# A change to a kernel

A Trainium2 kernel in Tile for eight cores. Each change is traced through the code before it is run; then its result is given, and at the end why.

## The inputs

From the reference program:

~~~python
kernel_name = 'mk_xattn_ffn_d1_seqx_r4_ace7ac'
~~~

The reference program's inputs, by name, type and shape, before any split over the cores:

~~~text
x: bfloat16 [64, 128, 256]
ctx_768: bfloat16 [64, 128, 192]
L0_xattn_Wq: bfloat16 [256, 1024]
L0_xattn_Wkv: bfloat16 [192, 2048]
L0_xattn_Wproj: bfloat16 [1024, 256]
L0_xattn_bproj: bfloat16 [256]
L0_ffn_gate_w: bfloat16 [8, 256]
L0_ffn_expert_w: bfloat16 [8, 256, 256]
L0_ffn_expert_b: bfloat16 [8, 256]
L0_ffn_combine_w: bfloat16 [256, 256]
~~~

## The kernel

This version passes the check below.

~~~python
from concourse import mybir, bass
from concourse.libnrt import PhysicalAddress, get_dma_mask_from_physical, logical_to_physical_core_id
from concourse.masks import make_identity
F32 = mybir.dt.float32
BF16 = mybir.dt.bfloat16
U32 = mybir.dt.uint32
ACTF = mybir.ActivationFunctionType
ALU = mybir.AluOpType
ET = mybir.EngineType
P = 128
NB = 8
C = 256
CTX = 192
H = 16
DK = 64
HD = H * DK
E = 8
EPS = 1e-5
KD = (0, 4, 2, 5, 4, 5, 4, 3)
SB = (3, 5)
SCALE = DK ** -0.5
CH = ((0, 2), (2, 4), (4, 5), (5, 6), (6, 7), (7, 8))
NCH = len(CH)
AHEAD = 150
GUARD_LO = 2.0 ** -60
GUARD_HI = 2.0 ** 60
ALL = [list(range(8))]
SHARD = ("core_a", "core_b", "hbm")
def input_shard_spec():
    return {
        "x": (SHARD, None, None),
        "ctx_768": (SHARD, None, None),
        "L0_ffn_expert_w": (SHARD, None, None),
        "L0_ffn_expert_b": (SHARD, None),
    }
def kernel(tc, ins, outs):
    nc = tc.nc
    out = outs[0]
    with (
        tc.sbuf_pool(name="const", bufs=1) as cp,
        tc.sbuf_pool(name="work", bufs=2) as wp,
        tc.psum_pool(name="ps", bufs=2) as pp,
    ):
        recv = cp.tile([P, 7, NB, C], BF16, name="recv")
        ewT = cp.tile([P, E, 2 * C], BF16, name="ewT")
        body(tc, nc, cp, wp, pp, recv, ewT, ins, out)
def body(tc, nc, cp, wp, pp, recv, ewT, ins, out):
    V, S, G, T = nc.vector, nc.scalar, nc.gpsimd, nc.tensor
    x, y = ins["x"], ins["ctx_768"]
    wq, wkv = ins["L0_xattn_Wq"], ins["L0_xattn_Wkv"]
    wproj, bproj = ins["L0_xattn_Wproj"], ins["L0_xattn_bproj"]
    gw, ew = ins["L0_ffn_gate_w"], ins["L0_ffn_expert_w"]
    eb, cw = ins["L0_ffn_expert_b"], ins["L0_ffn_combine_w"]
    def pS(name):
        return pp.tile([P, 1024], F32, name=name, tag="pS")
    def pf(name):
        return pp.tile([P, 512], F32, name=name, tag="pf", bufs=3)
    def pt(name):
        return pp.tile([P, 1024], BF16, name=name, tag="pt", bufs=1)
    y_sb = cp.tile([P, NB, CTX], BF16, name="y_sb")
    yl_sb = cp.tile([P, NB, P], BF16, name="yl_sb")
    x_sb = cp.tile([P, NB, C], BF16, name="x_sb")
    wq_sb = cp.tile([P, 2, HD], BF16, name="wq_sb")
    wkv_sb = cp.tile([P, 2, 2 * HD], BF16, name="wkv_sb")
    wp_sb = cp.tile([P, 8, C], BF16, name="wp_sb")
    bp_sb = cp.tile([P, C], BF16, name="bp_sb")
    ew_sb = cp.tile([P, 2, C], BF16, name="ew_sb")
    eb_sb = cp.tile([P, 2], BF16, name="eb_sb")
    gw_sb = cp.tile([E, C], BF16, name="gw_sb")
    cw_sb = cp.tile([P, 2, C], BF16, name="cw_sb")
    yv = y.rearrange("b p c -> (b p) c").rearrange("(g p j) c -> g p j c", g=2, j=4)
    def by_batch(o):
        return o.rearrange("p (b j i) -> p j b i", b=4, j=4)
    def by_slot(i):
        return i.rearrange("p (j b i) -> p j b i", j=4, b=4)
    with tc.high_priority():
        nc.sync.dma_start(out=y_sb[:, 0:4, :], in_=yv[0])
        nc.sync.dma_start(out=wkv_sb[:, 0, 0:HD], in_=wkv[0:P, 0:HD])
        nc.sync.dma_start(out=x_sb[:, 0:4, :], in_=x[0:4].rearrange("b p c -> p b c"))
        nc.sync.dma_start(out=wkv_sb[0:64, 1, 0:512], in_=wkv[P:CTX, 0:512])
        nc.sync.dma_start(out=wkv_sb[64:P, 1, 512:HD], in_=wkv[P:CTX, 512:HD])
        nc.sync.dma_start(out=wq_sb[:], in_=wq.rearrange("(k p) n -> p k n", p=P))
        nc.sync.dma_start(out=wkv_sb[:, 0, HD:], in_=wkv[0:P, HD:])
        for u in range(2):
            us = slice(HD + u * 512, HD + (u + 1) * 512)
            nc.sync.dma_start(out=wkv_sb[64 * u:64 * u + 64, 1, us], in_=wkv[P:CTX, us])
        nc.sync.dma_start(out=x_sb[:, 4:8, :], in_=x[4:8].rearrange("b p c -> p b c"))
        nc.sync.dma_start(out=y_sb[:, 4:8, :], in_=yv[1])
        nc.sync.dma_start(out=wp_sb[:], in_=wproj.rearrange("(k p) n -> p k n", p=P))
        nc.sync.dma_start(out=bp_sb[:], in_=bproj.rearrange("(o n) -> o n", o=1).to_broadcast([P, C]))
        nc.sync.dma_start(out=ew_sb[:], in_=ew[0].rearrange("(k p) h -> p k h", p=P))
        with nc.allow_non_contiguous_dma(reason="small bias"):
            nc.sync.dma_start(out=eb_sb[:], in_=eb[0].rearrange("(k p) -> p k", p=P))
        nc.sync.dma_start(out=gw_sb[:], in_=gw[:, :])
        nc.sync.dma_start(out=cw_sb[:], in_=cw.rearrange("(k p) h -> p k h", p=P))
    S.preload_act_table_set("natural_log_exp_and_others")
    ident = cp.tile([P, P], BF16, name="ident")
    make_identity(nc, ident[:])
    warm = cp.tile([P, 512], BF16, name="warm")
    V.memset(warm[:], 0.0)
    ones = cp.tile([P, 1], BF16, name="ones")
    V.memset(ones[:], 1.0)
    iota8 = cp.tile([P, 1, E], F32, name="iota8")
    G.iota(iota8[:, 0, :], pattern=[[1, E]], base=0, channel_multiplier=0, allow_small_or_imprecise_dtypes=True)
    magic = cp.tile([P, 4], U32, name="magic")
    V.memset(magic[:], 0x5F3759E0)
    v_sb = cp.tile([P, NB, H, DK + 1], BF16, name="v_sb")
    G.memset(v_sb[:, :, :, DK:DK + 1], 1.0)
    st = cp.tile([P, NB, 6], F32, name="st")
    mv = cp.tile([P, NB, 2], F32, name="mv")
    rstd = cp.tile([P, NB], F32, name="rstd")
    xn = cp.tile([P, NB, C], BF16, name="xn")
    xb = cp.tile([P, NB, C], F32, name="xb")
    xnT = cp.tile([P, 2, NB * P], BF16, name="xnT")
    yT = cp.tile([P, 2, NB * P], BF16, name="yT")
    qT = cp.tile([P, 8, NB * P], BF16, name="qT")
    kT = cp.tile([P, 8, NB * P], BF16, name="kT")
    cwT = cp.tile([P, 2, C], BF16, name="cwT")
    gwT = cp.tile([P, 2, E], BF16, name="gwT")
    ewm = cp.tile([P, 2 * C], BF16, name="ewm")
    x1 = cp.tile([P, NB, C], F32, name="x1")
    hT = cp.tile([P, 2, NB * P], BF16, name="hT")
    wgt = cp.tile([P, NB, E], F32, name="wgt")
    o_sb = cp.tile([P, NB, C], BF16, name="o_sb")
    mv2 = cp.tile([P, NB, 2], F32, name="mv2")
    r2 = cp.tile([P, NB], F32, name="r2")
    hn = cp.tile([P, NB, C], BF16, name="hn")
    G.memset(hn[:, :, 255:256], 1.0)
    diag = cp.tile([P, NB, E, P], BF16, name="diag")
    rcp = cp.tile([P, NB, H], F32, name="rcp")
    def evac(eng, o, i):
        if eng == "S":
            S.copy(o, i)
        else:
            V.tensor_copy(out=o, in_=i)
    def warmup(n):
        ps = pS("warm")
        for i in range(n):
            T.matmul(ps[:, 0:512], lhsT=warm[:, 0:P], rhs=warm[:], start=True, stop=True)
    def ln1_stats(b0, n):
        s = slice(b0, b0 + n)
        for b in range(b0, b0 + n):
            V.bn_stats(out=st[:, b, :], in_=x_sb[:, b, :])
        for b in range(b0, b0 + n):
            V.bn_aggr(out=mv[:, b, :], in_=st[:, b, :])
        V.tensor_scalar_add(rstd[:, s], mv[:, s, 1], EPS)
    def ln1_rstd(b0, n):
        s = slice(b0, b0 + n)
        S.activation(rstd[:, s], rstd[:, s], ACTF.Ln)
        S.activation(rstd[:, s], rstd[:, s], ACTF.Exp, scale=-0.5)
    def ln1_norm(g):
        for b in range(4 * g, 4 * g + 4):
            V.tensor_scalar(xn[:, b, :], x_sb[:, b, :], mv[:, b, 0:1], rstd[:, b:b + 1],
                            op0=ALU.subtract, op1=ALU.mult)
            G.tensor_tensor(out=xb[:, b, :], in0=x_sb[:, b, :], in1=bp_sb[:], op=ALU.add)
    def y_dup(g):
        s = slice(4 * g, 4 * g + 4)
        V.tensor_copy(out=yl_sb[:, s, :].rearrange("p b (o c) -> p b o c", o=2),
                      in_=y_sb[:, s, P:CTX].rearrange("p b (o c) -> p b o c", o=1).to_broadcast([P, 4, 2, 64]))
    def block(src, b, k):
        if src is y_sb and k:
            return yl_sb[:, b, :]
        return src[:, b, k * P:(k + 1) * P]
    def tr(src, dst, g, eng):
        ps = pt("tp")
        for k in range(2):
            for j in range(4):
                T.transpose(ps[:, (k * 4 + j) * P:(k * 4 + j + 1) * P], block(src, g * 4 + j, k), ident[:])
        cols = slice(g * 512, (g + 1) * 512)
        if src is y_sb:
            for k in range(2):
                evac(eng, by_batch(dst[:, k, cols]), by_slot(ps[:, k * 512:(k + 1) * 512]))
        else:
            evac(eng, dst[:, :, cols], ps[:].rearrange("p (k n) -> p k n", k=2))
    def tr_y0():
        pk = [pS("yk")[:].bitcast(BF16)[:, 0:512], pt("yk")[:, 0:512]]
        y_dup(0)
        for k in range(2):
            for j in range(4):
                T.transpose(pk[k][:, j * P:(j + 1) * P], block(y_sb, j, k), ident[:])
        V.tensor_copy(out=by_batch(yT[:, 0, 0:512]), in_=by_slot(pk[0]))
        S.copy(by_batch(yT[:, 1, 0:512]), by_slot(pk[1]))
    k0s = {}
    def k_first(ta, tb):
        ts = (ta, ta + 4, tb, tb + 4)
        if ta == 0:
            tiles = [pf("fk")[:], pf("fk")[:], pf("fk")[:], pt("fk")[:].bitcast(F32)]
        else:
            tiles = [ps[:, c:c + 512] for ps in (pS("fk"), pS("fk")) for c in (0, 512)]
        k0s.update(zip(ts, tiles))
        for t, ps in zip(ts, tiles):
            T.matmul(ps, lhsT=wkv_sb[:, 0, t * P:(t + 1) * P], rhs=yT[:, 0, 0:512], start=True, stop=False)
        for t in (tb, ta):
            for u in range(2):
                rows = slice(64 * u, 64 * u + 64)
                c0 = (t + 4 * u) * P
                T.matmul(k0s[t + 4 * u], lhsT=wkv_sb[rows, 1, c0:c0 + P], rhs=yT[rows, 1, 0:512],
                         start=False, stop=True)
    def k_evac(t, eng):
        evac(eng, kT[:, t, 0:512], k0s[t])
    def f_qk(which, g, t, eng):
        w, src, dst = (wq_sb, xnT, qT) if which == "q" else (wkv_sb, yT, kT)
        ns = slice(g * 512, (g + 1) * 512)
        ps = pf("f" + which)
        for k in range(2):
            T.matmul(ps[:], lhsT=w[:, k, t * P:(t + 1) * P], rhs=src[:, k, ns], start=k == 0, stop=k == 1)
        evac(eng, dst[:, t, ns], ps[:])
    vps = {}
    def v_left(b):
        vps[b] = [pf("fv"), pf("fv")]
        for u in range(2):
            rows = slice(64 * u, 64 * u + 64)
            T.matmul(vps[b][u][:], lhsT=yT[rows, 1, b * P:(b + 1) * P],
                     rhs=wkv_sb[rows, 1, HD + u * 512: HD + (u + 1) * 512], start=True, stop=False)
    def v_main(b, engs):
        for u, ps in enumerate(vps.pop(b)):
            T.matmul(ps[:], lhsT=yT[:, 0, b * P:(b + 1) * P],
                     rhs=wkv_sb[:, 0, HD + u * 512: HD + (u + 1) * 512], start=False, stop=True)
            evac(engs[u], v_sb[:, b, 8 * u:8 * u + 8, 0:DK], ps[:].rearrange("p (h d) -> p h d", h=8))
    kps = {}
    def k_left(t):
        kps[t] = [pf("fk")[:], pt("fk")[:].bitcast(F32)]
        for u in range(2):
            rows = slice(64 * u, 64 * u + 64)
            c0 = (t + 4 * u) * P
            T.matmul(kps[t][u], lhsT=wkv_sb[rows, 1, c0:c0 + P], rhs=yT[rows, 1, 512:1024], start=True, stop=False)
    def k_main(t, engs):
        for u in (1, 0):
            c0 = (t + 4 * u) * P
            T.matmul(kps[t][u], lhsT=wkv_sb[:, 0, c0:c0 + P], rhs=yT[:, 0, 512:1024], start=False, stop=True)
            evac(engs[u], kT[:, t + 4 * u, 512:1024], kps[t][u])
    def ew_prep(cc):
        G.tensor_tensor(out=ew_sb[:, :, 0:255], in0=ew_sb[:, :, 0:255],
                        in1=ew_sb[:, :, 255:256].to_broadcast([P, 2, 255]), op=ALU.subtract)
        G.tensor_copy(out=ew_sb[:, :, 255:256], in_=eb_sb[:].rearrange("p (a o) -> p a o", o=1))
        ps = pt("ewt")
        for k in range(2):
            for j in range(2):
                T.transpose(ps[:, (k * 2 + j) * P:(k * 2 + j + 1) * P], ew_sb[:, j, k * P:(k + 1) * P], ident[:])
        with tc.high_priority(offset=AHEAD):
            S.copy(ewm[:], ps[:, 0:512])
        inc = cc.remote_dma_broadcast_einops(ewT[:], ewm[:], remote_sem=cc.sems[0], repeat="R p f -> S p R f")
        cc.wait_inc(cc.sems[0], inc, acquire=[ewT[:]])
    def cw_prep():
        gcol = cp.tile([E, 1], F32, name="gcol")
        G.tensor_copy(out=gcol[:], in_=gw_sb[:, 255:256])
        G.tensor_scalar(gw_sb[:, 0:255], gw_sb[:, 0:255], gcol[:], None, op0=ALU.subtract)
        G.memset(gw_sb[:, 255:256], 0.0)
        ps = pt("cwt")
        for k in range(2):
            for j in range(2):
                T.transpose(ps[:, (k * 2 + j) * P:(k * 2 + j + 1) * P], cw_sb[:, j, k * P:(k + 1) * P], ident[:])
        for k in range(2):
            T.transpose(ps[:, 512 + k * E:512 + (k + 1) * E], gw_sb[:, k * P:(k + 1) * P], ident[0:E, 0:E])
        with tc.high_priority(offset=AHEAD):
            V.tensor_copy(out=cwT[:].rearrange("p k n -> p (k n)"), in_=ps[:, 0:512])
            V.tensor_copy(out=gwT[:].rearrange("p k n -> p (k n)"), in_=ps[:, 512:512 + 2 * E])
    def tok(b, n=1):
        return slice(b * P, (b + n) * P) if isinstance(b, int) else bass.ds(b * P, n * P)
    def bat(b, n=1):
        return slice(b, b + n) if isinstance(b, int) else bass.ds(b, n)
    def key(b):
        return b if isinstance(b, int) else "any"
    def after(later, earlier):
        tc.add_manual_dep(later.ins, earlier.ins.name,
                          mybir.DependencyInfo(mybir.DependencyClass.NoSync, mybir.DependencyReason.DATA),
                          reason="order on one engine")
    evs = {}
    pTs = {}
    ress = {}
    resTs = {}
    def s_mm(b, between=None):
        ns = slice(b * P, (b + 1) * P)
        pT = wp.tile([P, H, P], BF16, name="pT")
        pTs[b] = pT
        for hh in range(2):
            if hh == 1 and between is not None:
                between()
            ps = pS("s")
            for q in range(4):
                for par in range(2):
                    h = hh * 8 + q * 2 + par
                    rows = slice(par * 64, par * 64 + 64)
                    c0 = par * 512 + q * P
                    T.matmul(ps[:, c0:c0 + P], lhsT=kT[rows, h // 2, ns], rhs=qT[rows, h // 2, ns],
                             start=True, stop=True)
            o = pT[:, hh * 8:hh * 8 + 8, :].rearrange("p (q a) n -> p a q n", a=2)
            with tc.high_priority(offset=AHEAD):
                S.activation(o, ps[:].rearrange("p (a q n) -> p a q n", a=2, q=4), ACTF.Exp, scale=SCALE)
    def pv(b, halves=(0, 1)):
        if 0 in halves:
            ress[key(b)] = wp.tile([P, H, DK], BF16, name="res")
        pT, res = pTs[key(b)], ress[key(b)]
        for hh in halves:
            po = pS("po")
            pov = po[:].rearrange("p (a f) -> p a f", a=2)[:, :, 0:260].rearrange("p a (h d) -> p a h d", d=65)
            for q in range(8):
                h = hh * 8 + q
                T.matmul(pov[:, q // 4, q % 4, :], lhsT=pT[:, h, :], rhs=v_sb[:, b, h, :], start=True, stop=True)
            r = rcp[:, b, hh * 8:hh * 8 + 8].rearrange("p (a h o) -> p a h o", a=2, o=1)
            with tc.high_priority(offset=AHEAD):
                rc = V.reciprocal(r, pov[:, :, :, DK:DK + 1])
                mu = V.tensor_tensor(out=res[:, hh * 8:hh * 8 + 8, :].rearrange("p (a h) d -> p a h d", a=2),
                                in0=pov[:, :, :, 0:DK], in1=r.to_broadcast([P, 2, 4, DK]), op=ALU.mult)
            evs[key(b), hh] = rc, mu
        if isinstance(b, int) and b == 5:
            after(evs[b, 0][1], evs[b, 1][0])
    def r_tr(b, resT=None):
        resf = ress.pop(key(b))[:].rearrange("p h d -> p (h d)")
        pr = pt("rT")
        for t in range(8):
            T.transpose(pr[:, t * P:(t + 1) * P], resf[:, t * P:(t + 1) * P], ident[:])
        if resT is None:
            resT = wp.tile([P, 8, P], BF16, name="resT")
        resTs[key(b)] = resT
        with tc.high_priority(offset=AHEAD):
            V.tensor_copy(out=resT[:].rearrange("p t n -> p (t n)"), in_=pr[:])
    def r_dma(b):
        resT = wp.tile([P, 8, P], BF16, name="resT")
        resTs[b] = resT
        nc.sync.dma_start_transpose(out=resT[:], in_=ress.pop(b)[:].rearrange("p h d -> p (h d)"))
    def rsqrt_dve(r, n):
        sd = wp.tile([P, n], U32, name="sd")
        V.tensor_scalar(sd[:], r.bitcast(U32), 1, 0xFFFFFFFF, op0=ALU.logical_shift_right, op1=ALU.bitwise_xor)
        yv = wp.tile([P, n], F32, name="yv")
        yi = wp.tile([P, n], U32, name="yi")
        V.tensor_tensor(out=yi[:], in0=sd[:], in1=magic[:, 0:n], op=ALU.add)
        cur = yi[:].bitcast(F32)
        hv = wp.tile([P, n], F32, name="hv")
        V.tensor_scalar_mul(hv[:], r, -0.5)
        for it in range(3):
            t = wp.tile([P, n], F32, name="nt")
            V.tensor_tensor(out=t[:], in0=cur, in1=cur, op=ALU.mult)
            V.tensor_tensor(out=t[:], in0=t[:], in1=hv[:], op=ALU.mult)
            V.scalar_tensor_tensor(out=r if it == 2 else yv[:], in0=t[:], scalar=1.5, in1=cur,
                                   op0=ALU.add, op1=ALU.mult)
            cur = yv[:]
    def proj(b):
        resT = resTs.pop(key(b))
        po = pf("pj")
        for t in range(8):
            T.matmul(po[:, 0:C], lhsT=resT[:, t, :], rhs=wp_sb[:, t, :], start=t == 0, stop=t == 7)
        with tc.high_priority(offset=AHEAD):
            V.tensor_tensor(out=x1[:, b, :], in0=po[:, 0:C], in1=xb[:, b, :], op=ALU.add)
        if key(b) != 6:
            stats2(b)
    def stats2(b):
        st2 = wp.tile([P, 6], F32, name="st2")
        with tc.high_priority(offset=AHEAD if key(b) == 5 else 0):
            V.bn_stats(out=st2[:], in_=x1[:, b, :])
            V.bn_aggr(out=mv2[:, b, :], in_=st2[:])
    def ln2(b0, n, newton, engs):
        s = bat(b0, n)
        with tc.high_priority(offset=AHEAD):
            V.tensor_scalar_add(r2[:, s], mv2[:, s, 1], EPS)
            if not newton:
                S.activation(r2[:, s], r2[:, s], ACTF.Ln)
                evs["r2", key(b0)] = S.activation(r2[:, s], r2[:, s], ACTF.Exp, scale=-0.5)
        if newton:
            rsqrt_dve(r2[:, s], n)
        for j, e in zip(range(n), engs):
            b = b0 + j
            (V if e == "V" else G).tensor_scalar(hn[:, b, 0:255], x1[:, b, 0:255], mv2[:, b, 0:1], r2[:, bat(b)],
                                                 op0=ALU.subtract, op1=ALU.mult)
    def h_tr(b0, n):
        ph = pt("hT")
        for k in range(2):
            for j in range(n):
                T.transpose(ph[:, (k * n + j) * P:(k * n + j + 1) * P], hn[:, b0 + j, k * P:(k + 1) * P], ident[:])
        V.tensor_copy(out=hT[:, :, tok(b0, n)], in_=ph[:, 0:2 * n * P].rearrange("p (k n) -> p k n", k=2))
    def gate(b0, n, tanh, deng=G):
        pg = pf("pg")
        for j in range(n):
            for k in range(2):
                T.matmul(pg[:, j * E:(j + 1) * E], lhsT=hT[:, k, tok(b0 + j)], rhs=gwT[:, k, :], start=k == 0, stop=k == 1)
        mx = wp.tile([P, n, 8], F32, name="mx")
        mi = wp.tile([P, n, 8], U32, name="mi")
        ex = wp.tile([P, n, 8], F32, name="ex")
        sm = wp.tile([P, n], F32, name="sm")
        with tc.high_priority(offset=AHEAD):
            for j in range(n):
                V.max(out=mx[:, j, :], in_=pg[:, j * E:(j + 1) * E])
            V.tensor_tensor(out=ex[:], in0=mx[:], in1=mx[:, :, 0:1].to_broadcast([P, n, 8]), op=ALU.subtract)
        for j in range(n):
            V.max_index(out=mi[:, j, :], in_max=mx[:, j, :], in_values=pg[:, j * E:(j + 1) * E])
        mf = wp.tile([P, n, 2], F32, name="mf")
        V.tensor_copy(out=mf[:], in_=mi[:, :, 0:2])
        if tanh:
            th = wp.tile([P, n, 8], F32, name="th")
            S.activation(th[:], ex[:], ACTF.Tanh, scale=0.5)
            dn = wp.tile([P, n, 8], F32, name="dn")
            V.tensor_scalar(dn[:], th[:], -1.0, 1.0, op0=ALU.mult, op1=ALU.add)
            V.reciprocal(dn[:], dn[:])
            V.scalar_tensor_tensor(out=ex[:], in0=th[:], scalar=1.0, in1=dn[:], op0=ALU.add, op1=ALU.mult)
        else:
            with tc.high_priority(offset=AHEAD):
                S.activation(ex[:], ex[:], ACTF.Exp)
        V.tensor_reduce(out=sm[:], in_=ex[:], axis=mybir.AxisListType.X, op=ALU.add)
        V.reciprocal(sm[:], sm[:])
        w12 = wp.tile([P, n, 2], F32, name="w12")
        V.tensor_tensor(out=w12[:], in0=ex[:, :, 0:2], in1=sm[:].rearrange("p (n o) -> p n o", o=1).to_broadcast([P, n, 2]),
                        op=ALU.mult)
        eq = wp.tile([P, 2, n, E], F32, name="eq")
        for c in range(2):
            V.tensor_tensor(out=eq[:, c], in0=iota8[:].to_broadcast([P, n, E]),
                            in1=mf[:, :, c:c + 1].to_broadcast([P, n, E]), op=ALU.is_equal)
            V.tensor_tensor(out=eq[:, c], in0=eq[:, c], in1=w12[:, :, c:c + 1].to_broadcast([P, n, E]), op=ALU.mult)
        V.tensor_tensor(out=wgt[:, bat(b0, n), :], in0=eq[:, 0], in1=eq[:, 1], op=ALU.add)
        for j in range(n):
            for e in range(KD[b0 + j] if isinstance(b0, int) else 0, E):
                deng.tensor_scalar(diag[:, b0 + j, e, :], ident[:], wgt[:, b0 + j, e:e + 1], None, op0=ALU.mult)
    ss = {}
    def z(b, s_sb=None, halves=(0, 1), wait_for=None):
        ns = slice(b * P, (b + 1) * P)
        if s_sb is None:
            s_sb = wp.tile([P, E, C], BF16, name="s_sb", bufs=3)
        ss[b] = s_sb
        for hh in halves:
            fine = (b, hh) in ((0, 0), (NB - 1, 1))
            if not fine:
                ps = pS("z")
            for k, u in ((0, 0), (1, 0), (0, 1), (1, 1)):
                e0 = hh * 4 + u * 2
                if fine and k == 0:
                    zf = pf("zf")
                zu = zf[:] if fine else ps[:, u * 512:(u + 1) * 512]
                T.matmul(zu.rearrange("p (e d) -> p e d", e=2), lhsT=hT[:, k, ns],
                         rhs=ewT[:, e0:e0 + 2, k * C:(k + 1) * C],
                         start=k == 0, stop=k == 1)
                if fine and k == 1:
                    si = S.activation(s_sb[:, e0:e0 + 2, :].rearrange("p e d -> p (e d)"), zu, ACTF.Silu)
                    if wait_for is not None:
                        after(si, wait_for)
            if not fine:
                si = S.activation(s_sb[:, hh * 4:hh * 4 + 4, :].rearrange("p e d -> p (e d)"), ps[:], ACTF.Silu)
                if b in SB and hh == 1:
                    after(si, evs["sc", b])
                if b in SB and hh == 0:
                    evs["sc", b] = S.activation(s_sb[:, 3, :], s_sb[:, 3, :], ACTF.Copy, scale=wgt[:, b, 3:4])
    mTs = {}
    sss = {}
    def wsum(b):
        s_sb = ss.pop(b)
        sss[b] = s_sb
        k = KD[b]
        for e in range(k):
            if b in SB and e == 3:
                continue
            V.tensor_scalar(s_sb[:, e, :], s_sb[:, e, :], wgt[:, b, e:e + 1], None, op0=ALU.mult)
        for e in range(2, k, 2):
            n = min(2, k - e)
            V.tensor_tensor(out=s_sb[:, 0:n, :], in0=s_sb[:, 0:n, :], in1=s_sb[:, e:e + n, :], op=ALU.add)
        if k >= 2:
            V.tensor_tensor(out=s_sb[:, 0, :], in0=s_sb[:, 0, :], in1=s_sb[:, 1, :], op=ALU.add)
    def mixT(b):
        s_sb = sss.pop(b)
        k = KD[b]
        last = b == NB - 1
        terms = [(e, diag[:, b, e, :]) for e in range(k, E)]
        if k:
            terms.insert(len(terms) - 2 * last, (0, ident[:]))
        if last:
            pms = [pS("mT")[:, 0:P] for d in range(2)]
        else:
            pm = pf("mT")
            pms = [pm[:, d * P:(d + 1) * P] for d in range(2)]
        groups = [terms[:-3], terms[-3:-2], terms[-2:]] if last else [terms]
        n = 0
        for g in groups:
            for d in range(2):
                for m, (e, w) in enumerate(g):
                    T.matmul(pms[d], lhsT=s_sb[:, e, d * P:(d + 1) * P], rhs=w,
                             start=n + m == 0, stop=n + m == len(terms) - 1)
            n += len(g)
        mT = wp.tile([P, 2, P], BF16, name="mT")
        mTs[b] = mT
        if last:
            S.copy(mT[:, 0, :], pms[0])
            with tc.high_priority(offset=AHEAD):
                V.tensor_copy(out=mT[:, 1, :], in_=pms[1])
        else:
            S.copy(mT[:].rearrange("p k n -> p (k n)"), pm[:, 0:C])
    def comb(b):
        mT = mTs.pop(b)
        pc = pf("pc")
        for k in range(2):
            T.matmul(pc[:, 0:C], lhsT=mT[:, k, :], rhs=cwT[:, k, :], start=k == 0, stop=k == 1)
        V.tensor_tensor(out=o_sb[:, b, :], in0=pc[:, 0:C], in1=x1[:, b, :], op=ALU.add)
    def s_max(b):
        ns = tok(b)
        pT = wp.tile([P, H, P], BF16, name="pT")
        pTs[key(b)] = pT
        qb = xn[:, 0:4, :].rearrange("p b (t n) -> p (b t) n", n=P)
        kb = xn[:, 4:8, :].rearrange("p b (t n) -> p (b t) n", n=P)
        V.tensor_copy(out=qb, in_=qT[:, :, ns])
        V.tensor_copy(out=kb, in_=kT[:, :, ns])
        for hh in range(2):
            ps = pS("s")
            for q in range(4):
                for par in range(2):
                    h = hh * 8 + q * 2 + par
                    rows = slice(par * 64, par * 64 + 64)
                    c0 = par * 512 + q * P
                    T.matmul(ps[:, c0:c0 + P], lhsT=qb[rows, h // 2, :], rhs=kb[rows, h // 2, :],
                             start=True, stop=True)
            m = wp.tile([P, 8], F32, name="smax")
            V.tensor_reduce(out=m[:], in_=ps[:].rearrange("p (a n) -> p a n", a=8), axis=mybir.AxisListType.X, op=ALU.max)
            V.tensor_scalar_mul(m[:], m[:], -SCALE)
            pn = y_sb[:].rearrange("p b c -> p (b c)")[:, 0:8 * P].rearrange("p (a n) -> p a n", n=P)
            for c in range(8):
                S.activation(pn[:, c, :], ps[:, c * P:(c + 1) * P], ACTF.Exp, bias=m[:, c:c + 1], scale=SCALE)
            tp = pt("pT")
            for c in range(8):
                T.transpose(tp[:, c * P:(c + 1) * P], pn[:, c, :], ident[:])
            o = pT[:, hh * 8:hh * 8 + 8, :].rearrange("p (q a) n -> p a q n", a=2)
            V.tensor_copy(out=o, in_=tp[:].rearrange("p (a q n) -> p a q n", a=2, q=4))
    def safe_flag():
        c1 = wp.tile([P, NB * H], F32, name="c1")
        r = rcp[:].rearrange("p b h -> p (b h)")
        V.tensor_scalar(c1[:], r, GUARD_LO, None, op0=ALU.is_ge)
        cnt = wp.tile([P, 1], F32, name="cnt")
        V.scalar_tensor_tensor(out=c1[:], in0=r, scalar=GUARD_HI, in1=c1[:], op0=ALU.is_le, op1=ALU.mult,
                               accum_out=cnt[:])
        cb = wp.tile([P, 1], BF16, name="cb")
        V.tensor_copy(out=cb[:], in_=cnt[:])
        return cb
    def safe_load(cb):
        pg = pf("flag")
        T.matmul(pg[0:1, 0:1], lhsT=cb[:], rhs=ones[:], start=True, stop=True)
        fl = wp.tile([1, 1], mybir.dt.int32, name="fl")
        V.tensor_copy(out=fl[:], in_=pg[0:1, 0:1])
        return fl
    def flag_value(fl):
        return nc.values_load(fl[0:1, 0:1], engines=list(mybir.ALL_ENGINES))
    outv = out.rearrange("(r b) p c -> r p b c", b=NB)
    def send(cc, chunks):
        last = len(chunks) > 1
        for arm in tc.SwitchCoreId([ET.Pool, ET.SP]):
            node = arm.logical - arm.logical % 8
            rank = arm.logical % 8
            if rank == 0:
                for i in chunks:
                    bs = slice(*CH[i])
                    nc.sync.dma_start(out=outv[0][:, bs, :], in_=o_sb[:, bs, :])
                for i in chunks:
                    bs = slice(*CH[i])
                    cc.wait_entry_barrier(synchronizes=[recv[:, :, bs, :]])
                    cc.wait_inc(cc.sems[i], 7 * 8, acquire=[recv[:, :, bs, :]])
                    for b in range(*CH[i]):
                        nc.sync.dma_start(out=outv[1:8, :, b, :].rearrange("r p c -> p r c"), in_=recv[:, :, b, :])
            else:
                src = arm.pa.phys
                dst = logical_to_physical_core_id(node, arm.node_id_4, trn_type="TRN2")
                dpa = PhysicalAddress.from_phys(dst)
                full = get_dma_mask_from_physical(src, dst)
                avail = [q for q in range(16) if full >> q & 1]
                mask = sum(1 << q for q in avail[:8])
                for i in chunks:
                    bs = slice(*CH[i])
                    cc.remote_dma(recv[:, rank - 1, bs, :], o_sb[:, bs, :], remote_sem=cc.sems[i],
                                  local_sem=cc.sems[NCH] if last else None,
                                  pid=dpa.pnc, routing_id=dpa.rid, dma_engine_mask=mask)
                if last:
                    cc.wait_inc(cc.sems[NCH], 8 * len(chunks), block_collective=True,
                                acquire_for_writing=[o_sb[:, slice(CH[chunks[0]][0], NB), :]])
    with tc.block():
        with tc.manual_schedule(engines={ET.PE, ET.Activation, ET.DVE}):
            warmup(5)
            tr_y0()
            k_first(0, 3)
            ln1_stats(0, 2)
            ln1_rstd(0, 2)
            k_evac(7, "S")
            ln1_stats(2, 2)
            ln1_rstd(2, 2)
            ln1_norm(0)
            k_first(1, 2)
            for t in (0, 4, 3, 1):
                k_evac(t, "S")
            k_evac(2, "V")
            tr(xn, xnT, 0, "V")
            v_left(0)
            v_main(0, "SS")
            f_qk("q", 0, 0, "S")
            f_qk("q", 0, 1, "S")
            k_evac(5, "S")
            y_dup(1)
            ln1_stats(4, 4)
            tr(y_sb, yT, 1, "V")
            f_qk("q", 0, 2, "S")
            ln1_rstd(4, 4)
            f_qk("q", 0, 3, "V")
            ln1_norm(1)
            k_evac(6, "V")
            for t in range(4, 8):
                f_qk("q", 0, t, "S")
            tr(xn, xnT, 1, "V")
    with tc.manual_schedule(engines={ET.PE}):
        for i in range(NB):
            s_mm(i, (lambda: v_left(i + 1)) if 0 < i < NB - 1 else None)
            if i == 0:
                v_left(1)
            if i < 4:
                k_left(i)
                k_main(i, "SV")
                v_main(i + 1, "SV")
                pv(i, (0,))
            if i == 1:
                r_tr(0)
            if 4 <= i < NB - 1:
                v_main(i + 1, "SS")
            if i == NB - 1:
                z(0, None, (0,), evs["r2", 4])
            pv(i, (1,) if i < 4 else (0, 1))
            if 1 <= i < NB - 1:
                r_dma(i)
            if i < 4:
                f_qk("q", 1, 2 * i, "S")
            if i < 4:
                f_qk("q", 1, 2 * i + 1, "S")
            if i in (4, 6):
                h_tr(i - 4, 2)
            if i >= 1:
                proj(i - 1)
            if i == 0:
                with tc.collective(replica_groups=ALL, shared_outs=[ewT[:]], sems=1) as cc:
                    ew_prep(cc)
            if i == 1:
                cw_prep()
            if i in (4, 6):
                gate(i - 4, 2, False)
            if i in (2, 4, 6):
                ln2(i - 2, 2, False, "GG" if i == 2 else "VV")
        z(0, ss[0], (1,))
        with tc.high_priority(offset=AHEAD):
            cb = safe_flag()
        r7 = wp.tile([P, 8, P], BF16, name="resT")
        r_tr(7, r7)
        s1 = wp.tile([P, E, C], BF16, name="s_sb", bufs=3)
        z(1, s1, (0,))
        fl = safe_load(cb)
        z(1, s1, (1,))
        wsum(0)
        s0 = sss[0]
        flag = flag_value(fl)
    with tc.If(flag < NB * H * P):
        with tc.For_i(0, NB) as b:
            with tc.manual_schedule(engines={ET.PE}):
                s_max(b)
                pv(b)
                r_tr(b, r7)
                proj(b)
                ln2(b, 1, False, "V")
                h_tr(b, 1)
                gate(b, 1, False, V)
        with tc.manual_schedule(engines={ET.PE}):
            z(0, s0)
            wsum(0)
            z(1, s1)
    with tc.collective(replica_groups=ALL, shared_outs=[recv[:]], sems=NCH + 1) as cc:
        with tc.manual_schedule(engines={ET.PE}):
            ss[1] = s1
            sss[0] = s0
            resTs[7] = r7
            stats2(6)
            proj(7)
            mixT(0)
            h_tr(4, 2)
            ln2(6, 2, True, "VV")
            for i in range(2, NB):
                z(i, None, (0,))
                with tc.high_priority(offset=AHEAD if i == 5 else 0):
                    wsum(i - 1)
                if i == NB - 1:
                    comb(i - 2)
                    mixT(i - 1)
                z(i, ss[i], (1,))
                if i == 2:
                    gate(4, 2, True)
                if i == 3:
                    h_tr(6, 2)
                if i == 4:
                    gate(6, 2, True)
                if i < NB - 1:
                    comb(i - 2)
                    mixT(i - 1)
                else:
                    comb(i - 1)
                    wsum(i)
                    mixT(i)
                    comb(i)
                done = i - 1 if i < NB - 1 else NB
                for n, c in enumerate(CH[:-2]):
                    if i - 2 < c[1] <= done:
                        send(cc, [n])
            send(cc, [NCH - 2, NCH - 1])
~~~

## The check

Each version is built for the chip and then run in the instruction-level simulator with its race detector on. The run must end, and the outputs must be finite and agree with the reference within bounds. A version can fail by a data race, a semaphore race, a deadlock, NaN or inf, wrong values, a read of memory that it has not written, or a refusal by the build. The simulator fills memory that was never written with NaN and refuses most reads of bytes that still belong to an earlier tile. Tile gives a tile its slot at its first write; tiles of one tag take their slots in the order in which the code first writes them, while other ready work may be reordered; a deadlock over slots is found when the kernel is built.

## Change 1, to the kernel above

~~~diff
--- before.py
+++ after.py
@@ -119,7 +119,7 @@
     gwT = cp.tile([P, 2, E], BF16, name="gwT")
     ewm = cp.tile([P, 2 * C], BF16, name="ewm")
     x1 = cp.tile([P, NB, C], F32, name="x1")
-    hT = cp.tile([P, 2, NB * P], BF16, name="hT")
+    hT = cp.tile([P, NB, 2, P], BF16, name="hT")
     wgt = cp.tile([P, NB, E], F32, name="wgt")
     o_sb = cp.tile([P, NB, C], BF16, name="o_sb")
     mv2 = cp.tile([P, NB, 2], F32, name="mv2")
@@ -229,6 +229,26 @@
             c0 = (t + 4 * u) * P
             T.matmul(kps[t][u], lhsT=wkv_sb[:, 0, c0:c0 + P], rhs=yT[:, 0, 512:1024], start=False, stop=True)
             evac(engs[u], kT[:, t + 4 * u, 512:1024], kps[t][u])
+    def k_one(b, eng):
+        ps = pf("fk")
+        ns = slice(b * P, (b + 1) * P)
+        for u in range(2):
+            t = 3 + 4 * u
+            rows = slice(64 * u, 64 * u + 64)
+            T.matmul(ps[:, u * P:(u + 1) * P], lhsT=wkv_sb[rows, 1, t * P:(t + 1) * P], rhs=yT[rows, 1, ns],
+                     start=True, stop=False)
+            T.matmul(ps[:, u * P:(u + 1) * P], lhsT=wkv_sb[:, 0, t * P:(t + 1) * P], rhs=yT[:, 0, ns],
+                     start=False, stop=True)
+        evac(eng, kT[:, 3:8:4, ns], ps[:, 0:2 * P].rearrange("p (u n) -> p u n", u=2))
+    def q_one(b, eng):
+        ps = pf("fq")
+        ns = slice(b * P, (b + 1) * P)
+        for u in range(2):
+            t = 6 + u
+            for k in range(2):
+                T.matmul(ps[:, u * P:(u + 1) * P], lhsT=wq_sb[:, k, t * P:(t + 1) * P], rhs=xnT[:, k, ns],
+                         start=k == 0, stop=k == 1)
+        evac(eng, qT[:, 6:8, ns], ps[:, 0:2 * P].rearrange("p (u n) -> p u n", u=2))
     def ew_prep(cc):
         G.tensor_tensor(out=ew_sb[:, :, 0:255], in0=ew_sb[:, :, 0:255],
                         in1=ew_sb[:, :, 255:256].to_broadcast([P, 2, 255]), op=ALU.subtract)
@@ -319,6 +339,9 @@
         resT = wp.tile([P, 8, P], BF16, name="resT")
         resTs[b] = resT
         nc.sync.dma_start_transpose(out=resT[:], in_=ress.pop(b)[:].rearrange("p h d -> p (h d)"))
+    def h_dma(b0, n):
+        nc.sync.dma_start_transpose(out=hT[:, b0:b0 + n].rearrange("p b k n -> p (b k) n"),
+                                    in_=hn[:, b0:b0 + n, :].rearrange("p b c -> p (b c)"))
     def rsqrt_dve(r, n):
         sd = wp.tile([P, n], U32, name="sd")
         V.tensor_scalar(sd[:], r.bitcast(U32), 1, 0xFFFFFFFF, op0=ALU.logical_shift_right, op1=ALU.bitwise_xor)
@@ -366,13 +389,13 @@
         ph = pt("hT")
         for k in range(2):
             for j in range(n):
-                T.transpose(ph[:, (k * n + j) * P:(k * n + j + 1) * P], hn[:, b0 + j, k * P:(k + 1) * P], ident[:])
-        V.tensor_copy(out=hT[:, :, tok(b0, n)], in_=ph[:, 0:2 * n * P].rearrange("p (k n) -> p k n", k=2))
+                T.transpose(ph[:, (j * 2 + k) * P:(j * 2 + k + 1) * P], hn[:, b0 + j, k * P:(k + 1) * P], ident[:])
+        V.tensor_copy(out=hT[:, bat(b0, n)], in_=ph[:, 0:2 * n * P].rearrange("p (b k n) -> p b k n", k=2, n=P))
     def gate(b0, n, tanh, deng=G):
         pg = pf("pg")
         for j in range(n):
             for k in range(2):
-                T.matmul(pg[:, j * E:(j + 1) * E], lhsT=hT[:, k, tok(b0 + j)], rhs=gwT[:, k, :], start=k == 0, stop=k == 1)
+                T.matmul(pg[:, j * E:(j + 1) * E], lhsT=hT[:, b0 + j, k, :], rhs=gwT[:, k, :], start=k == 0, stop=k == 1)
         mx = wp.tile([P, n, 8], F32, name="mx")
         mi = wp.tile([P, n, 8], U32, name="mi")
         ex = wp.tile([P, n, 8], F32, name="ex")
@@ -411,7 +434,6 @@
                 deng.tensor_scalar(diag[:, b0 + j, e, :], ident[:], wgt[:, b0 + j, e:e + 1], None, op0=ALU.mult)
     ss = {}
     def z(b, s_sb=None, halves=(0, 1), wait_for=None):
-        ns = slice(b * P, (b + 1) * P)
         if s_sb is None:
             s_sb = wp.tile([P, E, C], BF16, name="s_sb", bufs=3)
         ss[b] = s_sb
@@ -424,7 +446,7 @@
                 if fine and k == 0:
                     zf = pf("zf")
                 zu = zf[:] if fine else ps[:, u * 512:(u + 1) * 512]
-                T.matmul(zu.rearrange("p (e d) -> p e d", e=2), lhsT=hT[:, k, ns],
+                T.matmul(zu.rearrange("p (e d) -> p e d", e=2), lhsT=hT[:, b, k, :],
                          rhs=ewT[:, e0:e0 + 2, k * C:(k + 1) * C],
                          start=k == 0, stop=k == 1)
                 if fine and k == 1:
@@ -600,26 +622,27 @@
             s_mm(i, (lambda: v_left(i + 1)) if 0 < i < NB - 1 else None)
             if i == 0:
                 v_left(1)
-            if i < 4:
+            if i < 3:
                 k_left(i)
                 k_main(i, "SV")
+            if i < 4:
                 v_main(i + 1, "SV")
                 pv(i, (0,))
             if i == 1:
                 r_tr(0)
             if 4 <= i < NB - 1:
                 v_main(i + 1, "SS")
+            if 3 <= i < NB - 1:
+                k_one(i + 1, "V")
+                q_one(i + 1, "S")
             if i == NB - 1:
                 z(0, None, (0,), evs["r2", 4])
             pv(i, (1,) if i < 4 else (0, 1))
             if 1 <= i < NB - 1:
                 r_dma(i)
-            if i < 4:
+            if i < 3:
                 f_qk("q", 1, 2 * i, "S")
-            if i < 4:
                 f_qk("q", 1, 2 * i + 1, "S")
-            if i in (4, 6):
-                h_tr(i - 4, 2)
             if i >= 1:
                 proj(i - 1)
             if i == 0:
@@ -631,6 +654,8 @@
                 gate(i - 4, 2, False)
             if i in (2, 4, 6):
                 ln2(i - 2, 2, False, "GG" if i == 2 else "VV")
+            if i in (2, 4):
+                h_dma(i - 2, 2)
         z(0, ss[0], (1,))
         with tc.high_priority(offset=AHEAD):
             cb = safe_flag()
~~~

### Trace

1. Hunks in order.
 - `hT` becomes `[P, NB, 2, P]`: 2048 elements per partition, as before.
 - New `k_one` takes one "pf" bank, reads `wkv_sb` and `yT`, and writes `kT[:, 3:8:4, ns]`.
 - New `q_one` takes one "pf" bank, reads `wq_sb` and `xnT`, and writes `qT[:, 6:8, ns]`.
 - New `h_dma` is a transposing DMA on the sync queue from `hn` to `hT`.
 - `h_tr`, `gate` and `z` are re-indexed for the new `hT`.
 - The loop limits `k_left`, `k_main` and `f_qk` to i<3, adds `k_one`/`q_one` for i=3..6, and puts `h_dma` at i=2 and 4 in place of `h_tr` at i=4 and 6.

2. Does every reader of `hT` follow the new layout? `h_tr` puts batch j, half k at column (2j+k)·128 of `ph` and copies with `"p (b k n) -> p b k n", k=2, n=P`. For n=2 that gives `[P,2,2,128]`, equal to `hT[:, bat(b0, n)]`. So hT[p,b,k,n] = hn[n,b,128k+p]. `gate` reads `hT[:, b0 + j, k, :]` and `z` reads `hT[:, b, k, :]`. No other reader is printed, and the removed `ns` in `z` has no remaining use there.

3. Fallback arm: `b` is a loop value. `bat(b,1)` gives `bass.ds(b,1)`, the output is `[P,1,2,128]` and the source with b=1 matches. `gate` indexes with `b0 + j`, the form already applied to `hn[:, b0 + j, ...]` as a PE operand. Shapes agree.

4. `h_dma(0,2)`: the input `hn[:, 0:2, :]` flattens to `[128,512]`, and the output is `[128,4,128]`. By the same block rule as `r_dma` (1024 columns to `[P,8,P]`), block t=2b+k holds hn[n,b,128k+p], equal to step 2. Dtype is 2 bytes, partitions 128, and the start offset is b0·512 bytes, so `b0=2` adds 1024, a multiple of 32. The Trainium skill's DMA page asks for an SBUF destination, an SP or ACT issuer, a 2-byte dtype and 32-byte alignment. The added offset keeps that alignment. The input rows are a slice of a longer partition row, contiguous within it.

5. Are all bytes of `hn` written before that DMA? Column 255 comes from `G.memset(hn[:, :, 255:256], 1.0)`. Columns 0:255 of batches 0,1 come from `ln2(0,2)` at i=2, traced just before `h_dma(0,2)`. Its x1 inputs come from `proj(0)` at i=1 and `proj(1)` at i=2. At i=4, `proj(3)` precedes `ln2(2,2)` and then `h_dma(2,2)`. Readers include `gate(0,2)` at i=4, `gate(2,2)` at i=6 and `z(0)` at i=7, all traced later, so tile history orders them on the DMA completion. Batches 4..7 still use `h_tr(4,2)` and `h_tr(6,2)`.

6. Could two transposing streams overlap, the silent corruption named on the DMA page? `r_dma` and `h_dma` are both issued from `nc.sync`, one stream. Against remote writes, `ew_prep` sends at i=0, and transposes already start at i=1 with `r_dma(1)`; the scheduler serializes transposes against remote sends. The last h_dma is traced before `r_dma(5)` and `r_dma(6)`, so the tail before the final collective is not extended in code order.

7. Sync queue cycle? `h_dma(0,2)` waits for GpSimd's `hn`, which needs `proj(1)` and `r_dma(1)`, both earlier. `h_dma(2,2)` needs `proj(3)` and `r_dma(3)`, traced at i=3. Nothing feeding an h_dma lies behind it.

8. Coverage of kT and qT for batches 4..7. `k_left(0..2)` covers t=0,4,1,5,2,6; the missing pair is t=3 and 7. `k_one` covers 3 and 7 through `t = 3 + 4 * u` and `3:8:4`. `f_qk` for i=0..2 covers t=0..5 and `q_one` covers 6,7. Calls run with b=4 at i=3, b=5 at i=4, b=6 at i=5 and b=7 at i=6. `s_mm(4)` follows at i=4 and `s_mm(7)` at i=7, each after its own call. No column is read unwritten, and `s_max` comes after all of them.

9. Operands of `k_one`. For u=0, `wkv_sb[0:64, 1, 384:512]` lies within the loaded `[0:64, 1, 0:512]`. For u=1, `wkv_sb[64:128, 1, 896:1024]` lies within the load of 512:HD. `yT[rows, 1, ns]` holds the 64 leftover features twice, from `y_dup(1)`. The sum is 64 leftover plus 128 main features, as in `k_left`/`k_main`. The 256 fp32 columns fit one bank, and the evacuation shapes are both `[128,2,128]`. `q_one` gives two groups of 128 columns, likewise.

10. Does `start=True` of u=1 spoil u=0? It clears has_written over the bank, but group u=0 is already closed by its `start=False, stop=True` matmul. Only bits are cleared, and columns 0:128 keep their data. The same holds in `q_one`, where u is outermost. PE is in manual order, so the groups do not interleave.

11. Row tiles: u=0 left uses rows 0:64, u=1 left uses rows 64:128, both into one bank. The PSUM page reports a collision for two writes from different row tiles of one tiling mode at the same time. Are these two adjacent? The printed order is tile 0, full array, tile 64, full array. The 128-row matmul between them needs the row groups of both, and matmuls start and complete in program order. A row-tile write followed by a full-array one into the same bank already occurs: `k_left` ends with u=1 and `k_main` begins with u=1. A full write followed by a row-tile write is in `k_first`. What is new is both row tiles meeting one bank. The full-array matmul appears to separate them, though the Trainium skill does not state this three-step case outright.

12. PSUM slots: "pf" has 3. At i=4, `v_left(5)` takes two and `v_main(5)` evacuates both; then `k_one`, `q_one`, proj and gate each take one and each has its evacuation traced right after. No held bank waits on a later allocation. At i=3, `k_left`'s "pt" use is gone, which only frees that single slot. The `after(...)` edge for b=5 concerns only the two `pv` halves on DVE, and the k_one evacuation does not depend on either.

13. Engine rules: `k_one` evacuates by VectorE and `q_one` by ScalarE, both from fp32 PSUM to bf16 SBUF. GpSimd gets no PSUM operand. Bank sharing between PE and the evacuating engine stays inside one tile, so the dependency is tracked.

14. Weighing: indices, coverage, has_written and slots all close. The riskiest new access is the second row tile in `k_one`'s bank, closed by the full-array `T.matmul(... lhsT=wkv_sb[:, 0, ...], start=False, stop=True)` between the two. Next is the sliced transpose DMA, closed by the matching block order in step 4. If a fault exists, a bank conflict is the likeliest; the forecast is a pass.

Verdict before the run: it passes the check (chance of passing: 77 in 100).

### Result

The version failed with a data race.

~~~text
concourse.bass_interp.WorkerRaceCondition: Worker process crashed during simulation: 1 (exit code 1), 2 (exit code 1), 3 (exit code 1), 4 (exit code 1), 5 (exit code 1), 6 (exit code 1), 7 (exit code 1), 8 (exit code 1)
Worker 1 raised bass_rust.PsumBankConflict: PSUM bank conflict (core 0): PE WRITE(fk_657) and the earlier PE WRITE(fk_657) both use PSUM bank 5, partitions 0-31, and nothing orders them: the earlier instruction is PE instruction #536 and engine PE is only synchronized with PE instructions through #494. PSUM collision: two Tensor Engine matmuls from different row tiles (stationary operands at SBUF partitions 0 and 64, tiling mode 64x128) write the same PSUM bank quadrant (partitions 0-127 and 0-127) without ordering. The PE array runs different row tiles of one tiling mode concurrently; on trn2 [cut]
Prior Instruction I-658 :  PE Matmult wait:S[DVE_88]>=65 out=[dt.float32@fk_657_set:[[512, 128], [1, 128]]] in=[dt.bfloat16@yT_155_set+1536:[[2048, 64], [1, 128]], dt.bfloat16@wkv_sb_109_set+2432:[[4096, 64], [1, 128]]] start_tensor_calc=True stop_tensor_calc=False tile_size=(64, 128) tile_position=(0, 0) ldweights=False  layer=timed_kernel
Current Instruction I-660 :  PE Matmult out=[dt.float32@fk_657_set+128:[[512, 128], [1, 128]]] in=[dt.bfloat16@yT_155_set+132608:[[2048, 64], [1, 128]], dt.bfloat16@wkv_sb_109_set+265088:[[4096, 64], [1, 128]]] start_tensor_calc=True stop_tensor_calc=False tile_size=(64, 128) tile_position=(64, 0) ldweights=False  layer=timed_kernel
Prior Instruction Traceback:
File "kernel.py", line 46, in kernel
body(tc, nc, cp, wp, pp, recv, ewT, ins, out)
File "kernel.py", line 636, in body
k_one(i + 1, "V")
File "kernel.py", line 238, in k_one
T.matmul(ps[:, u * P:(u + 1) * P], lhsT=wkv_sb[rows, 1, t * P:(t + 1) * P], rhs=yT[rows, 1, ns
~~~

## Trying a fix

The message names two row-tile writes into the one bank of `fk_657`: I-658, stationary rows at partition 0, columns from 0, and I-660, rows at partition 64, columns from 128. Both are `start_tensor_calc=True` matmuls of `k_one`, for u=0 and u=1. Step 11 of the trace saw this pair but let the full-array matmul between them count as order. I-660 prints no wait, and PE is synchronized with PE only through #494, while the earlier write is #536. The fault comes from the change's single `ps = pf("fk")` with `u * P` columns. The message is cut after "on trn2". A repair must give each row tile its own bank, as `v_left` and `k_left` do. Swapping row tiles fails, since `wkv_sb` columns 896:1024 are loaded only in rows 64:128. `q_one` uses full-array matmuls only, and `s_mm` and `s_max` split row tiles by bank.

~~~diff
--- before.py
+++ after.py
@@ -231,14 +231,14 @@
             evac(engs[u], kT[:, t + 4 * u, 512:1024], kps[t][u])
     def k_one(b, eng):
-        ps = pf("fk")
         ns = slice(b * P, (b + 1) * P)
         for u in range(2):
+            ps = pf("fk")
             t = 3 + 4 * u
             rows = slice(64 * u, 64 * u + 64)
-            T.matmul(ps[:, u * P:(u + 1) * P], lhsT=wkv_sb[rows, 1, t * P:(t + 1) * P], rhs=yT[rows, 1, ns],
+            T.matmul(ps[:, 0:P], lhsT=wkv_sb[rows, 1, t * P:(t + 1) * P], rhs=yT[rows, 1, ns],
                      start=True, stop=False)
-            T.matmul(ps[:, u * P:(u + 1) * P], lhsT=wkv_sb[:, 0, t * P:(t + 1) * P], rhs=yT[:, 0, ns],
+            T.matmul(ps[:, 0:P], lhsT=wkv_sb[:, 0, t * P:(t + 1) * P], rhs=yT[:, 0, ns],
                      start=False, stop=True)
-        evac(eng, kT[:, 3:8:4, ns], ps[:, 0:2 * P].rearrange("p (u n) -> p u n", u=2))
+            evac(eng, kT[:, t, ns], ps[:, 0:P])
     def q_one(b, eng):
         ps = pf("fq")
~~~

Each row tile now writes its own "pf" tile, and reuse of a slot waits for its evacuation. `v_main` has evacuated both of its tiles before `k_one` allocates, so the three slots suffice and no held tile waits on a later one. The remaining risk is a second fault in the change that the early stop hid, chiefly the sliced transposing DMA of `h_dma` or the new instruction order around it. Nothing printed points to one, so a pass is likely. Chance of passing: 86 in 100.

The patched version passed the check.

The pass confirms that separate "pf" tiles for the two row tiles remove the reported conflict and that three slots suffice; no chip ran the patched version. It cures the fault, since no `k_one` bank now takes both row tiles. It gives up the single strided evacuation for two copies per call; the rest of the change stays. The words "A repair must give each row tile its own bank" are too strict: a wait that orders the second row tile's write after the first would also meet the rule. `h_dma` was not tested alone.

## Why change 1 failed

The deciding rule is in the message and on the PSUM page of the Trainium skill: different row tiles of one tiling mode must not write the same quadrant of one bank at the same time, and software must order them; the message reports this pair although its columns are disjoint. Before the change, `k_left` kept them apart with `kps[t] = [pf("fk")[:], pt("fk")[:].bitcast(F32)]`.

On a chip: unclear. The page measured error 1004 or wrong sums for such pairs, but not with a full-array matmul between them (not run).

The trace in hindsight. Step 11 reached the place and closed it wrongly: "The full-array matmul appears to separate them". It assumed that starting and completing in program order keeps two row tiles' writes apart. The skill says that PSUM writes land in issue order, and separately that row tiles writing one bank need synchronization by software. `k_one` had none between the two.

The passing kernel showed the pattern to compare with: `v_left` uses two `pf("fv")` tiles, and `k_first` uses a bank per t (a tile of its own, or one 512-column half of a `pS` tile), so no bank there gets leftover matmuls from both row halves. The step noticed "What is new is both row tiles meeting one bank" and still passed it. Step 14 repeated the error without the doubt: it called this access "closed by the full-array" matmul, although it rightly named a bank conflict as the likeliest fault.

Step 12 counted the loss of `pt` in the new path as merely freeing a slot; it was also the loss of the second bank, which the patched version takes from "pf" instead. Step 6 leaned on serialization against remote sends. The patched version passed with `h_dma` in place, so the check found no fault there, though no run tested that point alone.

To carry over. When a change lets matmuls from different row tiles of one tiling mode (here K=64, from partitions 0 and 64) write the same quadrant of one PSUM bank, give each row tile its own bank or check for a real synchronization between their writes. One PSUM tile of two banks may serve both, as in `s_mm`, if each row tile keeps to its own bank. Neither disjoint columns nor a full-array matmul between them satisfied the checker.
